# A change to a kernel

A Trainium2 kernel in raw Bass. Each change is traced through the code before it is run; then its result is given, and at the end why.

## The inputs

The reference program's inputs, by name, type and shape:

~~~text
x: float32 [6250, 256]
src: int32 [100000]
dst: int32 [100000]
edge_type_16: int32 [100000]
edge_weight: float32 [100000]
edge_weight1: float32 [100000, 1]
L0_gnn_weight: float32 [256, 256]
L0_gnn_bias: float32 [256]
L1_gnn_weight: float32 [16, 256, 256]
L1_gnn_gate_weight: float32 [16, 256, 1]
L2_gnn_W: float32 [256, 256]
L2_gnn_att: float32 [1, 4, 128]
L2_gnn_b: float32 [256]
L3_gnn_W: float32 [256, 8, 32]
L3_gnn_att_src: float32 [8, 32]
L3_gnn_att_dst: float32 [8, 32]
L3_gnn_bias: float32 [256]
~~~

## The kernel

This version passes the check below. Parts that the changes do not touch are left out, as marked.

~~~python
from contextlib import ExitStack, contextmanager
import concourse.bass as bass
from concourse import mybir
F32 = mybir.dt.float32
I32 = mybir.dt.int32
BF16 = mybir.dt.bfloat16
ALU = mybir.AluOpType
ACT = mybir.ActivationFunctionType
AX = mybir.AxisListType
RMAX = bass.bass_isa.ReduceOp.max
P = 128
N, E, F, R = 6250, 100000, 256, 16
NT = (N + P - 1) // P
NP = NT * P
LAST = N - (NT - 1) * P
# ... lines 16 to 18 left out
NSR = SC * P
# ... lines 20 to 23 left out
H = 8
C = F // H
W = F + 2 * H
# ... lines 27 to 29 left out
class Chain:
    def __init__(self, eng, sem, n=0):
        self.eng, self.sem, self.n = eng, sem, n
    def __call__(self, ins):
        self.n = self.n + 1
        ins.then_inc(self.sem, 1)
        self.eng.wait_ge(self.sem, self.n)
@contextmanager
def semaphores(nc, prefix):
    held = []
    def sem(name):
        held.append(nc.alloc_semaphore(name=prefix + name))
        return held[-1]
    yield sem
    nc.clear_and_free_semaphores(held)
    nc.all_engine_barrier()
def freed(eng, sem, value):
    if not isinstance(value, int) or value > 0:
        eng.wait_ge(sem, value)
# ... lines 49 to 63 left out
    _, values = nc.values_load_multi_w_load_instructions(
        t["tile_row"][0:1, span(b * G, G)], engines=(eng.engine,), min_val=0, max_val=NT - 1,
        skip_runtime_bounds_check_because="a step's tile counts at most NT - 1 tile ends")
# ... lines 67 to 74 left out
def flat(ap):
    return ap.rearrange("a b -> (a b)")
def prepare(nc, t, ins):
    ctx = ExitStack()
    with ctx:
        def sb(name, shape, dt=F32):
            return ctx.enter_context(nc.sbuf_tensor("prep_" + name, shape, dt))
        sem = ctx.enter_context(semaphores(nc, "prep_"))
# ... lines 83 to 98 left out
        here, before = sb("here", [P, NSR]), sb("before", [P, NSR])
# ... lines 100 to 102 left out
        ps = [ctx.enter_context(nc.psum_tensor(f"prep_ps{i}", [P, 1024], F32)) for i in range(2)]
# ... lines 104 to 111 left out
        with nc.Block() as block:
# ... lines 113 to 168 left out
            def _(pool):
# ... lines 170 to 184 left out
                nc.gpsimd.affine_select(out=t["ident"][:, :], in_=t["ident"][:, :], compare_op=ALU.not_equal, fill=1.0,
                                        base=0, pattern=[[-1, P]], channel_multiplier=1).then_inc(s["consts"], 1)
                nc.gpsimd.affine_select(out=t["earlier"][:, :], in_=t["ones"][:, :], compare_op=ALU.is_gt, fill=0.0,
                                        base=0, pattern=[[-1, P]], channel_multiplier=1).then_inc(s["consts"], 1)
                v = t["valid"][:, (NT - 1) * H:NT * H]
                nc.gpsimd.affine_select(out=v, in_=v, compare_op=ALU.is_ge, fill=-BIG,
                                        base=LAST - 1, pattern=[[0, H]], channel_multiplier=-1).then_inc(s["consts"], 1)
# ... lines 192 to 199 left out
            def _(dve):
# ... lines 201 to 237 left out
                for k in range(FIELDS):
                    dve.wait_ge(s["turned"], k + 1)
                    v = t["edges"][:, :, k]
                    nc.vector.tensor_copy(v[:, 0:512], ps[k % 2][:, 0:512]).then_inc(s["taken"], 1)
                    nc.vector.tensor_copy(v[:, 512:NSR], ps[k % 2][:, 512:NSR]).then_inc(s["taken"], 1)
            @block.tensor
            def _(pe):
                pe.wait_ge(s["ready_t"], 1)
                nb = NB // BP
                nc.tensor.matmul(pc[:, 0:NT - 1], t["ones"][0:nb, :], count[0:nb, :], start=True, stop=True).then_inc(s["counted"], 1)
                pe.wait_ge(s["steps_ready"], 1)
                nc.tensor.transpose(pc[0:SC, 256:256 + P], tile_of[:, :], t["ident"][:, :]).then_inc(s["tile_t"], 1)
                pe.wait_ge(s["split_min"], 2)
                pe.wait_ge(s["tile_c"], 1)
                for k in range(2):
                    freed(pe, s["split_t"], k)
                    nc.tensor.transpose(pc[0:SC, 384:384 + P], split[:, k, :], t["ident"][:, :]).then_inc(s["split_p"], 1)
                pe.wait_ge(s["ready_t"], 2)
                for k in range(FIELDS):
                    if k >= 2:
                        pe.wait_ge(s["taken"], 2 * (k - 1))
                    for c in range(SC):
                        last = nc.tensor.transpose(ps[k % 2][:, c * P:(c + 1) * P], rows[k][:, c, :], t["ident"][:, :])
# ... lines 261 to 267 stand in the diff
        def sb(n, shape, dt=F32):
            return ctx.enter_context(nc.sbuf_tensor(name + n, shape, dt))
# ... lines 270 to 276 stand in the diff
            w = sb("w", [P, 2, F])
        stats = sb("stats", [P, NT, 6])
        mean, diff, var, std = (sb(n, [P, NT]) for n in ("mean", "diff", "var", "std"))
        rstd, shift = sb("rstd", [P, NT]), sb("shift", [P, NT])
        eps = sb("eps", [P, 1])
        h = sb("h", [P, 2, F])
        hT = sb("hT", [P, 2, 2, P])
        pT = [ctx.enter_context(nc.psum_tensor(name + f"pT{i}", [P, 512], F32)) for i in range(2)]
        if layer == 1:
            gate_w, gate, msg = sb("gate_w", [P, 2, R]), sb("gate", [P, 2, R]), sb("msg", [P, 2, R, F])
            pm = [ctx.enter_context(nc.psum_tensor(name + f"pm{i}", [P, 512], F32)) for i in range(4)]
            pg = [ctx.enter_context(nc.psum_tensor(name + f"pg{i}", [P, 512], F32)) for i in range(2)]
        else:
            pm = [ctx.enter_context(nc.psum_tensor(name + f"pm{i}", [P, 512], F32)) for i in range(2)]
# ... lines 291 to 297 stand in the diff
        weights_in, eps_set, chain, stat_done = sem("weights_in"), sem("eps_set"), sem("chain"), sem("stat_done")
        var_ready, std_ready, scale_ready = sem("var_ready"), sem("std_ready"), sem("scale_ready")
        normed, turned, copied, prod, taken, written = (both(n) for n in ("normed", "turned", "copied", "prod", "taken", "written"))
# ... lines 301 to 307 stand in the diff
                second(it, 0)
                first(it + 1, 0)
                second(it, 1)
            first(0, 0)
            pair(0)
            with eng.Fori(1, NT // 2) as it:
                pair(it)
            second(NT // 2, 0)
        def pipeline_two(eng, first, between, second):
            def pair(it, last=False):
# ... lines 318 to 320 left out
                if not last:
# ... lines 322 to 330 left out
            pair(NT // 2 - 1, last=True)
            second(NT // 2, 0)
        with nc.Block() as block:
            @block.sync
            def _(sp):
                if layer == 1:
                    for c in range(2):
                        sp.dma_start(w[:, c, :].rearrange("p (r o) -> p r o", r=R),
                                     ins[weight][:, c * P:(c + 1) * P, :].rearrange("r p o -> p r o")).then_inc(weights_in, 16)
                    with nc.allow_non_contiguous_dma(reason="small gate weights"):
# ... lines 341 to 356 stand in the diff
                        for slot in range(4):
                            sp.wait_ge(emptied[slot], it * 4 + (2 * par + 2))
                        sp.dma_start(t["msg_table"].rearrange("(r t p) f -> t p r f", r=R, p=P)[at(i)].rearrange("a p r f -> (a p) r f"),
                                     msg[:, par, :, :]).then_inc(written[par], 16)
                    if attention:
                        sp.wait_ge(scored[par], it + 1)
                        sp.dma_start(t["head_table"].rearrange("(t p) f -> t p f", p=P)[at(i)].rearrange("a p f -> (a p) f"),
                                     row[:, par, 0:F + H]).then_inc(written[par], 16)
                if layer == 0:
                    sp.wait_ge(zero_set, 1)
                    for a in t["sums"]:
                        sp.dma_start(a.rearrange("(t p) f -> p t f", p=P), zero[:, :].unsqueeze(1).to_broadcast([P, NT + 1, F])).then_inc(written[0], 16)
                    sp.wait_ge(written[0], 16 * K0)
                if layer:
                    store(0, 0)
                    store(0, 1)
                    with sp.Fori(1, NT // 2) as it:
                        store(it, 0)
                        store(it, 1)
# ... lines 376 to 381 stand in the diff
                act.wait_ge(var_ready, 1)
                nc.scalar.activation(std[:, :], var[:, :], ACT.Sqrt, bias=eps[:, 0:1]).then_inc(std_ready, 1)
                act.wait_ge(scale_ready, 1)
                def norm(it, par):
                    i = it * 2 + par
                    freed(act, turned[par], it)
                    nc.scalar.activation(h[:, par, :], t["x"][:, at(i), :].rearrange("p a f -> p (a f)"), ACT.Relu,
                                         bias=shift[:, at(i)], scale=rstd[:, at(i)]).then_inc(normed[par], 1)
                def copy(it, par):
                    freed(act, prod[par], it)
                    act.wait_ge(turned[par], it + 1)
                    nc.scalar.copy(hT[:, par, :, :].rearrange("p c n -> p (c n)"), pT[par][:, 0:F]).then_inc(copied[par], 1)
                def take(it, par):
                    i = it * 2 + par
                    if layer == 1:
                        act.wait_ge(gate_prod[par], it + 1)
                        freed(act, written[par], it * 16)
                        nc.scalar.activation(gate[:, par, :], pg[par][:, 0:R], ACT.Sigmoid).then_inc(taken[par], 1)
                        act.wait_ge(taken[par], it + 1)
                        for p in range(1, pairs, 2):
                            slot = p % 4
                            act.wait_ge(filled[slot], it * 4 + (2 * par + p // 4 + 1))
                            for r in range(2):
                                last = nc.scalar.activation(msg[:, par, 2 * p + r, :], pm[slot][:, r * F:(r + 1) * F], ACT.Copy,
                                                            scale=gate[:, par, 2 * p + r:2 * p + r + 1])
                            last.then_inc(emptied[slot], 1)
                        return
                    act.wait_ge(prod[par], it + 1)
# ... lines 410 to 417 left out
            def _(dve):
# ... lines 419 to 422 left out
                with dve.Fori(0, NT // 7) as c:
                    for k in range(7):
                        i = c * 7 + k
                        nc.vector.bn_stats(stats[:, at(i), :].rearrange("p a s -> p (a s)"),
                                           t["x"][:, at(i), :].rearrange("p a f -> p (a f)")).then_inc(stat_done, 1)
                dve.wait_ge(stat_done, NT)
                link(nc.vector.tensor_tensor(mean[:, :], stats[:, :, 1], stats[:, :, 4], ALU.add))
                link(nc.vector.tensor_tensor(diff[:, :], stats[:, :, 1], stats[:, :, 4], ALU.subtract))
                link(nc.vector.tensor_tensor(var[:, :], stats[:, :, 2], stats[:, :, 5], ALU.add))
                link(nc.vector.tensor_tensor(diff[:, :], diff[:, :], diff[:, :], ALU.mult))
                link(nc.vector.tensor_scalar_mul(diff[:, :], diff[:, :], 0.25))
                nc.vector.scalar_tensor_tensor(var[:, :], var[:, :], 1.0 / F, diff[:, :], ALU.mult, ALU.add).then_inc(var_ready, 1)
                dve.wait_ge(std_ready, 1)
                link(nc.vector.reciprocal(rstd[:, :], std[:, :]))
                nc.vector.scalar_tensor_tensor(shift[:, :], mean[:, :], -0.5, rstd[:, :], ALU.mult, ALU.mult).then_inc(scale_ready, 1)
                dve.wait_ge(weights_in, 16 * (4 if layer == 1 else n_weights))
                def copy(it, par):
                    if layer == 1:
                        freed(dve, filled[3], it * 4 + (2 * par - 2))
                    else:
                        freed(dve, prod[par], it)
                    dve.wait_ge(turned[par], it + 1)
                    nc.vector.tensor_copy(hT[:, par, :, :].rearrange("p c n -> p (c n)"), pT[par][:, 0:F]).then_inc(copied[par], 1)
                def finish(it, par):
                    i = it * 2 + par
                    if layer == 1:
                        dve.wait_ge(taken[par], it + 1)
                        for p in range(0, pairs, 2):
                            slot = p % 4
                            dve.wait_ge(filled[slot], it * 4 + (2 * par + p // 4 + 1))
                            nc.vector.tensor_tensor(msg[:, par, 2 * p:2 * p + 2, :], pm[slot][:, :].rearrange("p (r f) -> p r f", r=2),
                                                    gate[:, par, 2 * p:2 * p + 2].unsqueeze(2).to_broadcast([P, 2, F]), ALU.mult).then_inc(emptied[slot], 1)
# ... lines 455 to 484 stand in the diff
                def turn(it, par):
                    pe.wait_ge(normed[par], it + 1)
                    freed(pe, copied[par], it)
                    for c in range(2):
                        last = nc.tensor.transpose(pT[par][:, c * P:(c + 1) * P], h[:, par, c * P:(c + 1) * P], t["ident"][:, :])
                    last.then_inc(turned[par], 1)
                def multiply(it, par):
                    pe.wait_ge(copied[par], it + 1)
                    if layer != 1:
                        freed(pe, taken[par], it)
                        for c in range(2):
                            last = nc.tensor.matmul(pm[par][:, 0:F], hT[:, par, c, :], w[:, c, :], start=c == 0, stop=c == 1)
                        last.then_inc(prod[par], 1)
                        return
                    freed(pe, taken[par], it)
                    for c in range(2):
                        last = nc.tensor.matmul(pg[par][:, 0:R], hT[:, par, c, :], gate_w[:, c, :], start=c == 0, stop=c == 1)
                    last.then_inc(gate_prod[par], 1)
                    for p in range(pairs):
                        slot = p % 4
                        freed(pe, emptied[slot], it * 4 + (2 * par + p // 4))
                        for c in range(2):
                            last = nc.tensor.matmul(pm[slot][:, :], hT[:, par, c, :], w[:, c, p * 2 * F:(p + 1) * 2 * F], start=c == 0, stop=c == 1)
                        last.then_inc(filled[slot], 1)
                pipeline(pe, turn, multiply)
def scatter_edges(nc, t, ins):
    name = "e0_"
    ctx = ExitStack()
    with ctx:
        def sb(n, shape, dt=F32):
            return ctx.enter_context(nc.sbuf_tensor(name + n, shape, dt))
        sem = ctx.enter_context(semaphores(nc, name))
        def both(n):
            return [sem(n + "0"), sem(n + "1")]
        srow = sb("srow", [P, 2, G, P])
        stage = sb("stage", [P, 2, G, FIELDS])
        S, M = sb("S", [P, 2, G, P]), sb("M", [P, 2, G, P])
        SM = sb("SM", [P, 2, G, P])
# ... lines 523 to 525 left out
        p_sm = [ctx.enter_context(nc.psum_tensor(name + f"psm{i}", [P, 4, P], F32)) for i in range(2)]
        p_sum = [ctx.enter_context(nc.psum_tensor(name + f"psum{i}", [P, 2, F], F32)) for i in range(4)]
        rows_in = both("rows_in")
        added = [sem(f"added{k}") for k in range(K0)]
        chain, pace, made, indexed = (sem(n) for n in ("chain", "pace", "made", "indexed"))
        sm_done, sm_copied, sum_done, sum_copied = (sem(n) for n in ("sm_done", "sm_copied", "sum_done", "sum_copied"))
        LINKS = 4
        with nc.Block() as block:
            @block.sync
            def _(sp):
                def load(it, u):
                    b = it * 2 + u
                    freed(sp, made, b - 1)
                    sp.dma_start(srow[:, u, :, :].rearrange("p g e -> p (g e)"),
                                 flat(t["src_step"][span(b * G, G), :]).partition_broadcast(P)).then_inc(rows_in[u], 16)
                batches(sp, load, 2)
            @block.vector
            def _(dve):
                def batch(it, u):
# ... lines 545 to 554 left out
                    for g in range(G):
                        last = nc.vector.scalar_tensor_tensor(unused[:, g, :], srow[:, u, g, :], stage[:, u, g, SRC:SRC + 1],
# ... lines 557 to 582 left out
                                                    t["agg"][:, bass.ds(tile[g], 1), 0:F].rearrange("p a f -> p (a f)"), start=True, stop=True)
# ... lines 584 to 615 left out
    TC = 7
    ctx = ExitStack()
    with ctx:
        part = ctx.enter_context(nc.sbuf_tensor("f0_part", [P, 2, K0, TC, F], F32))
        bias = ctx.enter_context(nc.sbuf_tensor("f0_bias", [P, F], F32))
        sem = ctx.enter_context(semaphores(nc, "f0_"))
        bias_in, parts_in, part_used, chain = sem("bias_in"), [sem("parts_in0"), sem("parts_in1")], sem("part_used"), sem("chain")
        with nc.Block() as block:
            @block.sync
            def _(sp):
                sp.dma_start(bias[:, :], ins["L0_gnn_bias"].partition_broadcast(P)).then_inc(bias_in, 16)
                for c in range(NT // TC):
                    freed(sp, part_used, c - 1)
                    for k in range(K0):
                        rows = t["sums"][k][c * TC * P:(c + 1) * TC * P, :]
                        sp.dma_start(part[:, c % 2, k, :, :], rows.rearrange("(t p) f -> p t f", p=P)).then_inc(parts_in[c % 2], 16)
            @block.vector
            def _(dve):
                link = Chain(dve, chain)
                dve.wait_ge(bias_in, 16)
                for c in range(NT // TC):
                    x, some = t["x"][:, c * TC:(c + 1) * TC, :], part[:, c % 2]
                    link(nc.vector.tensor_tensor(x, x, bias[:, :].unsqueeze(1).to_broadcast([P, TC, F]), ALU.add))
                    dve.wait_ge(parts_in[c % 2], (c // 2 + 1) * 16 * K0)
                    link(nc.vector.tensor_tensor(some[:, 0:2], some[:, 0:2], some[:, 2:4], ALU.add))
                    link(nc.vector.tensor_tensor(some[:, 0], some[:, 0], some[:, 1], ALU.add))
                    nc.vector.tensor_tensor(x, x, some[:, 0], ALU.add).then_inc(part_used, 1)
def relation_edges(nc, t, ins):
    name = "e1_"
    ctx = ExitStack()
    with ctx:
        def sb(n, shape, dt=F32):
            return ctx.enter_context(nc.sbuf_tensor(name + n, shape, dt))
        sem = ctx.enter_context(semaphores(nc, name))
        U = 4
        stage = sb("stage", [P, 2, G, FIELDS])
        S = sb("S", [P, 2, G, P])
        index = sb("index", [P, U, G], I32)
        rows = sb("rows", [P, U, G, F])
        p_sum = [ctx.enter_context(nc.psum_tensor(name + f"psum{i}", [P, 2, F], F32)) for i in range(4)]
# ... lines 656 to 660 left out
            def _(pool):
                def batch(it, u):
                    b = it * U + u
                    pool.wait_ge(indexed, b + 1)
                    freed(pool, sum_done, (b - (U - 1)) * 4)
                    pool.sem_inc(pace, 1)
                    for g in range(G):
                        nc.gpsimd.indirect_dma_start(rows[:, u, g, :], None, t["msg_table"][:, :],
                                                     bass.IndirectOffsetOnAxis(ap=index[:, u, g:g + 1], axis=0)).then_inc(gathered[u][g], 16)
                batches(pool, batch, U)
# ... lines 671 to 697 left out
                        row = t["agg"][:, bass.ds(tile[g], 1), 0:F].rearrange("p a f -> p (a f)")
# ... lines 699 to 712 left out
            def _(pe):
                def batch(it, u):
                    b = it * U + u
                    pe.wait_ge(made, b + 1)
                    for g in range(G):
                        if g % 2 == 0:
                            freed(pe, added, ((b - 1) * G + (g + 2)) * 2)
                        pe.wait_ge(gathered[u][g], it * 16 + 16)
                        last = nc.tensor.matmul(p_sum[g // 2][:, g % 2, :], S[:, u % 2, g, :], rows[:, u, g, :], start=True, stop=True)
                        if g % 2:
                            last.then_inc(sum_done, 1)
                batches(pe, batch, U)
def attention_edges(nc, t, ins, layer):
    name = f"a{layer}_"
    leaky = layer == 3
    ctx = ExitStack()
    with ctx:
        def sb(n, shape, dt=F32):
            return ctx.enter_context(nc.sbuf_tensor(name + n, shape, dt))
        def bank(n):
            return ctx.enter_context(nc.psum_tensor(name + n, [P, 512], F32))
        sem = ctx.enter_context(semaphores(nc, name))
        U = 4
        HG = H * G
        J = G + 1
        HJ = H * J
# ... lines 739 to 747 left out
        turned = sb("turned", [P, 2, H, J])
        up, top = sb("up", [HJ, P]), sb("top", [HJ, P])
# ... lines 750 to 757 left out
        scale = sb("scale", [P, H])
# ... lines 759 to 774 left out
        with nc.Block() as block:
            @block.sync
            def _(sp):
                def load(it, u):
                    b = it * U + u
                    freed(sp, s["scanned"], b - 1)
                    sp.dma_start(new_dst[:, u % 2, :], t["flag_rows"][span(b, 1)].rearrange("a h g e -> (a h g) e")).then_inc(new_in[u % 2], 16)
                    if leaky:
                        freed(sp, s["st_made"], b)
                        sp.dma_start(loc_row[:, :], flat(t["loc_step"][span(b * G, G), :]).partition_broadcast(P)).then_inc(loc_in, 16)
                batches(sp, load, U)
            @block.gpsimd
            def _(pool):
                nc.gpsimd.memset(rows[:, :, :, F:W], 0.0).then_inc(s["rows_set"], 1)
                pool.wait_ge(s["rows_set"], 1)
                def batch(it, u):
                    b = it * U + u
                    pool.wait_ge(s["indexed"], b + 1)
                    for g in range(G):
                        freed(pool, s["sum_done"], (b - U) * G + (g + 1))
                        pool.sem_inc(s["pace"], 1)
                        nc.gpsimd.indirect_dma_start(rows[:, u, g, 0:F + H], None, t["head_table"][:, :],
                                                     bass.IndirectOffsetOnAxis(ap=index[:, u, g:g + 1], axis=0)).then_inc(gathered[u], 16)
                batches(pool, batch, U)
# ... lines 799 to 922 left out
                        nc.vector.tensor_tensor(here, v, tops, ALU.subtract).then_inc(s["z_ready"], 1)
                        dve.wait_ge(s["raised"], b + 1)
                        nc.vector.tensor_tensor(z[0:1, 0, HG:], z[0:1, 0, HG:], top0, ALU.subtract).then_inc(s["z_ready"], 1)
# ... lines 926 to 943 left out
                    nc.vector.tensor_tensor(z[0:1, 0, HG:], z[0:1, 0, HG:], z[0:1, 1, HG:], ALU.min).then_inc(s["z_ready"], 1)
                    dve.wait_ge(s["z_ready"], b * 2 + 1)
                    nc.vector.tensor_tensor(z[:, 0, :], z[:, 0, :], z[:, 1, :], ALU.subtract).then_inc(s["z_ready"], 1)
# ... lines 947 to 962 left out
                        here = t["agg"][:, bass.ds(tile[g], 1), :].rearrange("p a f -> p (a f)")
# ... lines 964 to 970 left out
                            nc.vector.tensor_tensor(here[:, V], here[:, V], scale[:, :], ALU.mult).then_inc(s["old_scaled"], 1)
# ... lines 972 to 1030 left out
            def _(pe):
                def turn(it, u):
                    pe.wait_ge(s["packed"], it * U + u + 1)
                    pe.sem_inc(s["turn_pace"], 1)
                    nc.tensor.transpose(p_turn, turned[:, u % 2, :, :].rearrange("p h g -> p (h g)"), t["ident"][:, :]).then_inc(s["turned"], 1)
                def dst_scores(it, u, tile):
# ... lines 1037 to 1040 left out
                    for g in range(G):
                        last = nc.tensor.matmul(p_a[:, g * 3 * H:(g + 1) * 3 * H], ST[:, g * P:(g + 1) * P],
# ... lines 1043 to 1048 left out
                    nc.tensor.transpose(p_last, up[:, P - 1:P], t["ident"][0:HJ, 0:HJ])
                    nc.tensor.transpose(p_first, top[:, 0:1], t["ident"][0:HJ, 0:HJ]).then_inc(s["ends_turned"], 1)
# ... lines 1051 to 1054 left out
                    nc.tensor.transpose(p_carried[:, 0:1], flat1(join_up[:, u % 2, :, :]), t["ident"][0:1, 0:1])
                    nc.tensor.transpose(p_carried[:, 1:2], join_down[:, 1:HJ + 1], t["ident"][0:1, 0:1]).then_inc(s["carried_done"], 1)
# ... lines 1057 to 1060 left out
                    nc.tensor.transpose(p_top, top[:, :], t["ident"][0:HJ, 0:HJ]).then_inc(s["top_done"], 1)
# ... lines 1062 to 1075 left out
                def batch(it, u):
# ... lines 1077 to 1088 left out
                    if exists(b + 3):
                        turn(*ahead(it, u, 3))
                turn(0, 0)
                if leaky:
                    pe.wait_ge(s["split_off"], 5)
                for u in range(2):
                    turn_ends(0, u)
                    turn_joined(0, u)
                    if leaky:
                        dst_scores(0, u, tiles_of(nc, pe, t, u))
# ... lines 1099 to 1174 stand in the diff
    with ctx:
        bias = ctx.enter_context(nc.sbuf_tensor("f3_bias", [P, F], F32))
        inv = ctx.enter_context(nc.sbuf_tensor("f3_inv", [P, NT, H], F32))
        sem = ctx.enter_context(semaphores(nc, "f3_"))
        bias_in, chain, finished, stored = sem("bias_in"), sem("chain"), sem("finished"), sem("stored")
        with nc.Block() as block:
            @block.sync
            def _(sp):
                sp.dma_start(bias[:, :], ins["L3_gnn_bias"].partition_broadcast(P)).then_inc(bias_in, 16)
                for c in range(NT // TC):
                    sp.wait_ge(finished, c + 1)
                    full = min(TC, NT - 1 - c * TC)
                    rows = slice(c * TC * P, (c * TC + full) * P)
                    sp.dma_start(out[rows, :].rearrange("(t p) f -> p t f", p=P), t["x"][:, c * TC:c * TC + full, :]).then_inc(stored, 16)
                sp.dma_start(out[(NT - 1) * P:N, :], t["x"][0:LAST, NT - 1, :]).then_inc(stored, 16)
                sp.wait_ge(stored, 16 * (NT // TC + 1))
            @block.vector
            def _(dve):
                link = Chain(dve, chain)
                link(nc.vector.tensor_scalar_add(inv[:, :, :], t["agg"][:, :, F:F + H], 1e-16))
                link(nc.vector.reciprocal(inv[:, :, :], inv[:, :, :]))
                dve.wait_ge(bias_in, 16)
                for c in range(NT // TC):
                    some = slice(c * TC, (c + 1) * TC)
                    feats, x = t["agg"][:, some, 0:F], t["x"][:, some, :]
                    by_head = feats.rearrange("p t (h c) -> p t h c", h=H)
                    link(nc.vector.tensor_tensor(by_head, by_head, inv[:, some, :].unsqueeze(3).to_broadcast([P, TC, H, C]), ALU.mult))
                    link(nc.vector.tensor_tensor(feats, feats, bias[:, :].unsqueeze(1).to_broadcast([P, TC, F]), ALU.add))
                    nc.vector.scalar_tensor_tensor(x, feats, 0.0, x, ALU.max, ALU.add).then_inc(finished, 1)
def program(nc, ins, out):
    ctx = ExitStack()
    with ctx:
        def sb(name, shape, dt=F32):
            return ctx.enter_context(nc.sbuf_tensor(name, shape, dt))
        def dram(name, shape, dt=F32):
            return nc.dram_tensor(name, shape, dt, kind="Internal").ap()
        t = {
# ... lines 1212 to 1216 left out
            "ones": sb("ones", [P, P]), "ident": sb("ident", [P, P]), "earlier": sb("earlier", [P, P]),
# ... lines 1218 to 1226 left out
        t["agg"] = sb("agg", [P, NT, W])
        t["dst_score"], t["src_score"] = sb("dst_score", [P, NT, H]), sb("src_score", [P, NT, H])
        t["msg_table"] = dram("msg_table", (R * NP, F))
        t["sums"] = [dram(f"sums{k}", (NP + P, F)) for k in range(K0)]
        t["head_table"] = dram("head_table", (NP, F + H))
        prepare(nc, t, ins)
        nodes(nc, t, ins, 0)
        scatter_edges(nc, t, ins)
        finish_scatter(nc, t, ins)
        nodes(nc, t, ins, 1)
# ... lines 1237 to 1244 stand in the diff
          "L1_gnn_weight", "L1_gnn_gate_weight", "L2_gnn_W", "L2_gnn_att", "L2_gnn_b", "L3_gnn_W",
          "L3_gnn_att_src", "L3_gnn_att_dst", "L3_gnn_bias"]
def kernel(**inputs):
    import numpy as np
    import concourse.bacc as bacc
    from concourse.bass_utils import run_bass_kernel_spmd
    nc = bacc.Bacc("TRN2", target_bir_lowering=False, num_devices=1)
    arrays, ins = {}, {}
    for name in INPUTS:
        a = np.ascontiguousarray(inputs[name])
        arrays[f"in_{name}"] = a
        ins[name] = nc.dram_tensor(f"in_{name}", a.shape, mybir.dt.from_np(a.dtype), kind="ExternalInput").ap()
    out = nc.dram_tensor("result", (N, F), F32, kind="ExternalOutput").ap()
    program(nc, ins, out)
    return run_bass_kernel_spmd(nc, [arrays], core_ids=[0]).results[0]["result"]
~~~

## The check

Each version is built for the chip and then run in the instruction-level simulator with its race detector on. The run must end, and the outputs must be finite and agree with the reference within bounds. A version can fail by a data race, a semaphore race, a deadlock, NaN or inf, wrong values, a read of memory that it has not written, or a refusal by the build. The simulator fills memory that was never written with NaN and refuses most reads of bytes that still belong to an earlier tile.

## Change 1, to the kernel above

~~~diff
--- before.py
+++ after.py
@@ -261,7 +261,7 @@
                     last.then_inc(s["turned"], 1)
 def nodes(nc, t, ins, layer):
     name = f"n{layer}_"
-    attention = layer >= 2
+    attention = layer == 2
     pairs = R // 2 if layer == 1 else 0
     ctx = ExitStack()
     with ctx:
@@ -270,7 +270,7 @@
         sem = ctx.enter_context(semaphores(nc, name))
         def both(n):
             return [sem(n + "0"), sem(n + "1")]
-        weight = {0: "L0_gnn_weight", 1: "L1_gnn_weight", 2: "L2_gnn_W", 3: "L3_gnn_W"}[layer]
+        weight = {0: "L0_gnn_weight", 1: "L1_gnn_weight", 2: "L2_gnn_W"}[layer]
         if layer == 1:
             w = t["agg"][:, :, :].rearrange("p t f -> p (t f)")[:, 0:2 * R * F].rearrange("p (c o) -> p c o", c=2)
         else:
@@ -291,7 +291,8 @@
         if layer == 0:
             zero, zero_set = sb("zero", [P, F]), sem("zero_set")
         if attention:
-            heads = 4 if layer == 2 else H
+            heads = 4
+            bias, bias_in, biased = sb("bias", [P, F]), sem("bias_in"), sem("biased")
             att = sb("att", [P, 2, F])
             row = sb("row", [P, 2, W])
             act_h, weighed, score = sb("act_h", [P, F]), sb("weighed", [P, 2, F]), sb("score", [P, 2, H])
@@ -301,7 +302,7 @@
         gate_prod, scored = both("gate_prod"), both("scored")
         filled = [sem(f"filled{i}") for i in range(4)]
         emptied = [sem(f"emptied{i}") for i in range(4)]
-        n_weights = {0: 1, 1: 2, 2: 3, 3: 3}[layer]
+        n_weights = {0: 1, 1: 2, 2: 3}[layer]
         def pipeline(eng, first, second):
             def pair(it):
                 first(it, 1)
@@ -341,16 +342,13 @@
                         for c in range(2):
                             sp.dma_start(gate_w[:, c, :], ins["L1_gnn_gate_weight"][:, c * P:(c + 1) * P, 0].rearrange("r p -> p r")).then_inc(weights_in, 16)
                 else:
-                    src = ins[weight] if layer != 3 else ins[weight].rearrange("f h d -> f (h d)")
-                    sp.dma_start(w[:, :, :], src.rearrange("(c p) o -> p c o", p=P)).then_inc(weights_in, 16)
+                    sp.dma_start(w[:, :, :], ins[weight].rearrange("(c p) o -> p c o", p=P)).then_inc(weights_in, 16)
                 if layer == 2:
                     a = ins["L2_gnn_att"]
                     for k in range(2):
                         sp.dma_start(att[:, k, :].rearrange("p (h d) -> p h d", h=4),
                                      a[0, :, k * 64:(k + 1) * 64].partition_broadcast(P)).then_inc(weights_in, 16)
-                if layer == 3:
-                    for k, n in enumerate(("L3_gnn_att_src", "L3_gnn_att_dst")):
-                        sp.dma_start(att[:, k, :], flat(ins[n]).partition_broadcast(P)).then_inc(weights_in, 16)
+                    sp.dma_start(bias[:, :], ins["L2_gnn_b"].partition_broadcast(P)).then_inc(bias_in, 16)
                 def store(it, par):
                     i = it * 2 + par
                     if layer == 1:
@@ -376,6 +374,15 @@
                     store(NT // 2, 0)
                     sp.wait_ge(written[0], 16 * (NT // 2 + 1))
                     sp.wait_ge(written[1], 16 * (NT // 2))
+            if attention:
+                @block.gpsimd
+                def _(pool):
+                    pool.wait_ge(bias_in, 16)
+                    for i in range(NT):
+                        pool.wait_ge(normed[i % 2], i // 2 + 1)
+                        last = nc.gpsimd.tensor_tensor(t["x"][:, i, :], t["x"][:, i, :], bias[:, :], ALU.add)
+                    last.then_inc(biased, 1)
+                    pool.wait_ge(biased, 1)
             @block.scalar
             def _(act):
                 act.wait_ge(eps_set, 1)
@@ -455,30 +462,27 @@
                     if attention:
                         dve.wait_ge(taken[par], it + 1)
                         feats = row[:, par, 0:F]
-                        base = 5 if layer == 2 else 3
-                        k0 = (it * 2 + par) * base + n_links
+                        k0 = (it * 2 + par) * 5 + n_links
                         k = 0
                         def step(ins_):
                             nonlocal k
                             k += 1
                             ins_.then_inc(chain, 1)
                             dve.wait_ge(chain, k0 + k)
-                        if layer == 2:
-                            step(nc.vector.scalar_tensor_tensor(act_h[:, :], feats, 0.2, feats, ALU.mult, ALU.max))
-                            feats = act_h[:, :]
+                        step(nc.vector.scalar_tensor_tensor(act_h[:, :], feats, 0.2, feats, ALU.mult, ALU.max))
+                        feats = act_h[:, :]
                         step(nc.vector.tensor_tensor(weighed[:, :, :], feats.unsqueeze(1).to_broadcast([P, 2, F]), att[:, :, :], ALU.mult))
                         step(nc.vector.reduce_sum(score[:, :, 0:heads], weighed[:, :, :].rearrange("p k (h d) -> p k h d", h=heads), AX.X))
                         rep = H // heads
                         dup = [score[:, k_, 0:heads].unsqueeze(2).to_broadcast([P, heads, rep]) for k_ in range(2)]
                         here = at(i)
                         nc.vector.tensor_copy(t["dst_score"][:, here, :].rearrange("p a (h r) -> p (a h) r", r=rep), dup[1]).then_inc(chain, 1)
-                        if layer == 2:
-                            nc.vector.tensor_copy(t["src_score"][:, here, :].rearrange("p a (h r) -> p (a h) r", r=rep), dup[0]).then_inc(chain, 1)
+                        nc.vector.tensor_copy(t["src_score"][:, here, :].rearrange("p a (h r) -> p (a h) r", r=rep), dup[0]).then_inc(chain, 1)
                         nc.vector.tensor_copy(row[:, par, F:F + H].rearrange("p (h r) -> p h r", r=rep), dup[0]).then_inc(scored[par], 1)
                 n_links = link.n
                 pipeline(dve, (lambda it, par: None) if attention else copy, finish)
                 if attention:
-                    dve.wait_ge(chain, n_links + NT * (5 if layer == 2 else 3))
+                    dve.wait_ge(chain, n_links + NT * 5)
             @block.tensor
             def _(pe):
                 pe.wait_ge(weights_in, 16 * (4 if layer == 1 else n_weights))
@@ -1099,76 +1103,187 @@
                     turn_maxima(0, u)
                     turn(0, u + 1)
                 batches(pe, batch, U)
-def finish_global(nc, t, ins):
+def middle(nc, t, ins):
+    TC = 7
+    NC = NT // TC
+    RR = 4
     ctx = ExitStack()
     with ctx:
         def sb(n, shape, dt=F32):
-            return ctx.enter_context(nc.sbuf_tensor("f2_" + n, shape, dt))
-        sem = ctx.enter_context(semaphores(nc, "f2_"))
-        h = sb("h", [P, NT, F])
-        bias = sb("bias", [P, F])
+            return ctx.enter_context(nc.sbuf_tensor("m_" + n, shape, dt))
+        def bank(n):
+            return ctx.enter_context(nc.psum_tensor("m_" + n, [P, 512], F32))
+        sem = ctx.enter_context(semaphores(nc, "m_"))
+        def both(n):
+            return [sem(n + "0"), sem(n + "1")]
+        old_h = sb("old_h", [P, 2, TC, F])
         m, own, q, top, low = (sb(n, [P, NT, H]) for n in ("m", "own", "q", "top", "low"))
         best, best_all, part, inv = (sb(n, [P, H]) for n in ("best", "best_all", "part", "inv"))
-        pz = ctx.enter_context(nc.psum_tensor("f2_pz", [P, 512], F32))
-        h_in, bias_in, chain, best_ready, all_ready, exp_in, exp_out, part_ready, z_ready = (
-            sem(n) for n in ("h_in", "bias_in", "chain", "best_ready", "all_ready", "exp_in", "exp_out", "part_ready", "z_ready"))
+        w, att, folded = sb("w", [P, 2, W]), sb("att", [P, 2, F]), sb("folded", [P, 2, F])
+        stats = sb("stats", [P, 2, TC, 6])
+        mean, diff, var, std = (sb(n, [P, TC]) for n in ("mean", "diff", "var", "std"))
+        rstd, shift, eps = sb("rstd", [P, NT]), sb("shift", [P, NT]), sb("eps", [P, 1])
+        h, hT, row = sb("h", [P, 2, F]), sb("hT", [P, 2, 2, P]), sb("row", [P, RR, W])
+        pz = bank("pz")
+        pT, pm = [bank(f"pT{i}") for i in range(2)], [bank(f"pm{i}") for i in range(2)]
+        names = ["chain", "best_ready", "all_ready", "exp_in", "exp_out", "part_ready", "z_ready", "own_set", "old_scaled", "old_used",
+                 "w_in", "att_in", "folds", "folds_set", "eps_set", "stat_done", "var_ready", "std_ready", "scale_ready", "dst_set"]
+        s = {n: sem(n) for n in names}
+        h_in = both("h_in")
+        normed, turned, copied, prod, taken = (both(n) for n in ("normed", "turned", "copied", "prod", "taken"))
+        stored = [sem(f"stored{k}") for k in range(RR)]
         everywhere = [P, NT, H]
+        head_rows = t["head_table"].rearrange("(t p) f -> p t f", p=P)
+        def chunk(c):
+            return slice(c * TC, (c + 1) * TC)
         with nc.Block() as block:
             @block.sync
             def _(sp):
-                sp.dma_start(h[:, :, :], t["head_table"].rearrange("(t p) f -> p t f", p=P)[:, :, 0:F]).then_inc(h_in, 16)
-                sp.dma_start(bias[:, :], ins["L2_gnn_b"].partition_broadcast(P)).then_inc(bias_in, 16)
+                def load(c):
+                    freed(sp, s["old_used"], c - 1)
+                    sp.dma_start(old_h[:, c % 2, :, :], head_rows[:, chunk(c), 0:F]).then_inc(h_in[c % 2], 16)
+                load(0)
+                sp.dma_start(w[:, :, 0:F], ins["L3_gnn_W"].rearrange("f h d -> f (h d)").rearrange("(c p) o -> p c o", p=P)).then_inc(s["w_in"], 16)
+                for k, n in enumerate(("L3_gnn_att_src", "L3_gnn_att_dst")):
+                    sp.dma_start(att[:, k, :], flat(ins[n]).partition_broadcast(P)).then_inc(s["att_in"], 16)
+                load(1)
+                for i in range(NT):
+                    if i % TC == TC - 1 and i // TC + 2 < NC:
+                        load(i // TC + 2)
+                    sp.wait_ge(taken[i % 2], i // 2 + 1)
+                    sp.dma_start(head_rows[:, i, :], row[:, i % RR, 0:F + H]).then_inc(stored[i % RR], 16)
+                for k in range(RR):
+                    sp.wait_ge(stored[k], 16 * ((NT - k + RR - 1) // RR))
             @block.vector
             def _(dve):
-                link = Chain(dve, chain)
+                link = Chain(dve, s["chain"])
                 agg, x = t["agg"], t["x"]
                 den, tail = agg[:, :, F:F + H], agg[:, :, F + H:W]
+                def by_head(x_):
+                    return x_.rearrange("p t (h c) -> p t h c", h=H)
+                heads = [P, TC, H, C]
+                def spread(some):
+                    return some.unsqueeze(3).to_broadcast(heads)
                 link(nc.vector.tensor_scalar(m[:, :, :], den, 0.0, -BIG, ALU.is_equal, ALU.mult))
                 link(nc.vector.tensor_tensor(m[:, :, :], m[:, :, :], tail, ALU.add))
                 link(nc.vector.tensor_tensor(top[:, :, :], m[:, :, :], t["src_score"][:, :, :], ALU.max))
                 link(nc.vector.tensor_tensor(m[:, :, :], m[:, :, :], top[:, :, :], ALU.subtract))
-                nc.vector.tensor_tensor(own[:, :, :], t["src_score"][:, :, :], top[:, :, :], ALU.subtract).then_inc(exp_in, 1)
+                nc.vector.tensor_tensor(own[:, :, :], t["src_score"][:, :, :], top[:, :, :], ALU.subtract).then_inc(s["exp_in"], 1)
                 link(nc.vector.tensor_tensor(q[:, :, :], top[:, :, :], t["dst_score"][:, :, :], ALU.add))
                 link(nc.vector.tensor_tensor(q[:, :, :], q[:, :, :], t["valid"][:, :].rearrange("p (t h) -> p t h", h=H), ALU.add))
-                nc.vector.tensor_reduce(best[:, :], q[:, :, :].rearrange("p t h -> p h t"), AX.X, ALU.max).then_inc(best_ready, 1)
-                dve.wait_ge(all_ready, 1)
-                nc.vector.tensor_tensor(q[:, :, :], q[:, :, :], best_all[:, :].unsqueeze(1).to_broadcast(everywhere), ALU.subtract).then_inc(exp_in, 1)
-                dve.wait_ge(exp_out, 3)
+                nc.vector.tensor_reduce(best[:, :], q[:, :, :].rearrange("p t h -> p h t"), AX.X, ALU.max).then_inc(s["best_ready"], 1)
+                nc.vector.memset(eps[:, :], 1e-5).then_inc(s["eps_set"], 1)
+                dve.wait_ge(s["w_in"], 16)
+                dve.wait_ge(s["att_in"], 32)
+                for c in range(2):
+                    link(nc.vector.tensor_tensor(folded[:, :, :], w[:, c, 0:F].unsqueeze(1).to_broadcast([P, 2, F]), att[:, :, :], ALU.mult))
+                    link(nc.vector.reduce_sum(w[:, c, F:W].rearrange("p (k h) -> p k h", k=2), folded[:, :, :].rearrange("p k (h d) -> p k h d", h=H), AX.X))
+                nc.vector.memset(low[:, 0, 0:1], 0.0).then_inc(s["folds_set"], 1)
+                dve.wait_ge(s["all_ready"], 1)
+                nc.vector.tensor_tensor(q[:, :, :], q[:, :, :], best_all[:, :].unsqueeze(1).to_broadcast(everywhere), ALU.subtract).then_inc(s["exp_in"], 1)
+                dve.wait_ge(s["exp_out"], 3)
+                dve.wait_ge(s["folds_set"], 1)
                 link(nc.vector.tensor_tensor(low[:, :, :], den, m[:, :, :], ALU.mult))
                 link(nc.vector.tensor_tensor(low[:, :, :], low[:, :, :], own[:, :, :], ALU.add))
                 link(nc.vector.tensor_tensor(low[:, :, :], low[:, :, :], q[:, :, :], ALU.mult))
-                nc.vector.reduce_sum(part[:, :], low[:, :, :].rearrange("p t h -> p h t"), AX.X).then_inc(part_ready, 1)
-                dve.wait_ge(z_ready, 1)
+                nc.vector.reduce_sum(part[:, :], low[:, :, :].rearrange("p t h -> p h t"), AX.X).then_inc(s["part_ready"], 1)
+                dve.wait_ge(s["z_ready"], 1)
                 link(nc.vector.reciprocal(inv[:, :], pz[:, 0:H]))
                 link(nc.vector.tensor_tensor(q[:, :, :], q[:, :, :], inv[:, :].unsqueeze(1).to_broadcast(everywhere), ALU.mult))
+                nc.vector.tensor_tensor(own[:, :, :], own[:, :, :], q[:, :, :], ALU.mult).then_inc(s["own_set"], 1)
                 link(nc.vector.tensor_tensor(m[:, :, :], m[:, :, :], q[:, :, :], ALU.mult))
-                link(nc.vector.tensor_tensor(own[:, :, :], own[:, :, :], q[:, :, :], ALU.mult))
-                def by_head(x_):
-                    return x_.rearrange("p t (h c) -> p t h c", h=H)
-                heads = [P, NT, H, C]
-                feats = agg[:, :, 0:F]
-                dve.wait_ge(h_in, 16)
-                dve.wait_ge(bias_in, 16)
-                link(nc.vector.tensor_tensor(by_head(feats), by_head(feats), m[:, :, :].unsqueeze(3).to_broadcast(heads), ALU.mult))
-                link(nc.vector.tensor_tensor(by_head(h[:, :, :]), by_head(h[:, :, :]), own[:, :, :].unsqueeze(3).to_broadcast(heads), ALU.mult))
-                link(nc.vector.tensor_tensor(h[:, :, :], h[:, :, :], feats, ALU.add))
-                link(nc.vector.tensor_tensor(h[:, :, :], h[:, :, :], bias[:, :].unsqueeze(1).to_broadcast([P, NT, F]), ALU.add))
-                link(nc.vector.tensor_tensor(x[:, :, :], x[:, :, :], h[:, :, :], ALU.add))
+                for c in range(NC):
+                    some = chunk(c)
+                    feats, xs, st = agg[:, some, 0:F], x[:, some, :], stats[:, c % 2, :, :]
+                    link(nc.vector.tensor_tensor(by_head(feats), by_head(feats), spread(m[:, some, :]), ALU.mult))
+                    link(nc.vector.tensor_tensor(xs, xs, feats, ALU.add))
+                    dve.wait_ge(s["old_scaled"], c + 1)
+                    nc.vector.tensor_tensor(xs, xs, old_h[:, c % 2, :, :], ALU.add).then_inc(s["old_used"], 1)
+                    dve.wait_ge(s["old_used"], c + 1)
+                    for k in range(TC):
+                        nc.vector.bn_stats(st[:, k, :], x[:, c * TC + k, :]).then_inc(s["stat_done"], 1)
+                    dve.wait_ge(s["stat_done"], (c + 1) * TC)
+                    freed(dve, s["std_ready"], c)
+                    link(nc.vector.tensor_tensor(diff[:, :], st[:, :, 1], st[:, :, 4], ALU.subtract))
+                    nc.vector.tensor_tensor(mean[:, :], st[:, :, 1], st[:, :, 4], ALU.add)
+                    link(nc.vector.tensor_tensor(var[:, :], st[:, :, 2], st[:, :, 5], ALU.add))
+                    link(nc.vector.scalar_tensor_tensor(diff[:, :], diff[:, :], 0.25, diff[:, :], ALU.mult, ALU.mult))
+                    nc.vector.scalar_tensor_tensor(var[:, :], var[:, :], 1.0 / F, diff[:, :], ALU.mult, ALU.add).then_inc(s["var_ready"], 1)
+                    dve.wait_ge(s["std_ready"], c + 1)
+                    link(nc.vector.reciprocal(rstd[:, some], std[:, :]))
+                    nc.vector.scalar_tensor_tensor(shift[:, some], mean[:, :], -0.5, rstd[:, some], ALU.mult, ALU.mult).then_inc(s["scale_ready"], 1)
             @block.gpsimd
             def _(pool):
-                pool.wait_ge(best_ready, 1)
-                nc.gpsimd.partition_all_reduce(best_all[:, :], best[:, :], P, RMAX).then_inc(all_ready, 1)
+                pool.wait_ge(s["best_ready"], 1)
+                nc.gpsimd.partition_all_reduce(best_all[:, :], best[:, :], P, RMAX).then_inc(s["all_ready"], 1)
+                pool.wait_ge(s["own_set"], 1)
+                def scale_old(c):
+                    pool.wait_ge(h_in[c % 2], 16 * (c // 2 + 1))
+                    old = old_h[:, c % 2, :, :].rearrange("p t (h c) -> p t h c", h=H)
+                    nc.gpsimd.tensor_tensor(old, old, own[:, chunk(c), :].unsqueeze(3).to_broadcast([P, TC, H, C]), ALU.mult).then_inc(s["old_scaled"], 1)
+                scale_old(0)
+                scale_old(1)
+                for c in range(NC):
+                    for i in range(c * TC, (c + 1) * TC):
+                        pool.wait_ge(taken[i % 2], i // 2 + 1)
+                        nc.gpsimd.tensor_copy(t["dst_score"][:, i, :], row[:, i % RR, F + H:W]).then_inc(s["dst_set"], 1)
+                        if i == c * TC and c + 2 < NC:
+                            scale_old(c + 2)
+                pool.wait_ge(s["dst_set"], NT)
             @block.scalar
             def _(act):
-                act.wait_ge(exp_in, 1)
-                nc.scalar.activation(m[:, :, :], m[:, :, :], ACT.Exp).then_inc(exp_out, 1)
-                nc.scalar.activation(own[:, :, :], own[:, :, :], ACT.Exp).then_inc(exp_out, 1)
-                act.wait_ge(exp_in, 2)
-                nc.scalar.activation(q[:, :, :], q[:, :, :], ACT.Exp).then_inc(exp_out, 1)
+                act.wait_ge(s["exp_in"], 1)
+                nc.scalar.activation(m[:, :, :], m[:, :, :], ACT.Exp).then_inc(s["exp_out"], 1)
+                nc.scalar.activation(own[:, :, :], own[:, :, :], ACT.Exp).then_inc(s["exp_out"], 1)
+                act.wait_ge(s["exp_in"], 2)
+                nc.scalar.activation(q[:, :, :], q[:, :, :], ACT.Exp).then_inc(s["exp_out"], 1)
+                act.wait_ge(s["eps_set"], 1)
+                def take(i):
+                    act.wait_ge(prod[i % 2], i // 2 + 1)
+                    if i >= RR:
+                        act.wait_ge(stored[i % RR], 16 * (i // RR))
+                        act.wait_ge(s["dst_set"], i - RR + 1)
+                    nc.scalar.copy(row[:, i % RR, :], pm[i % 2][:, 0:W]).then_inc(taken[i % 2], 1)
+                def copy(i):
+                    freed(act, prod[i % 2], i // 2)
+                    act.wait_ge(turned[i % 2], i // 2 + 1)
+                    nc.scalar.copy(hT[:, i % 2, :, :].rearrange("p c n -> p (c n)"), pT[i % 2][:, 0:F]).then_inc(copied[i % 2], 1)
+                for i in range(NT):
+                    if i % TC == 0:
+                        act.wait_ge(s["var_ready"], i // TC + 1)
+                        nc.scalar.activation(std[:, :], var[:, :], ACT.Sqrt, bias=eps[:, 0:1]).then_inc(s["std_ready"], 1)
+                        act.wait_ge(s["scale_ready"], i // TC + 1)
+                    freed(act, turned[i % 2], i // 2)
+                    nc.scalar.activation(h[:, i % 2, :], t["x"][:, i, :], ACT.Relu, bias=shift[:, i:i + 1], scale=rstd[:, i:i + 1]).then_inc(normed[i % 2], 1)
+                    if i >= 1:
+                        copy(i - 1)
+                    if i >= 2:
+                        take(i - 2)
+                copy(NT - 1)
+                take(NT - 2)
+                take(NT - 1)
             @block.tensor
             def _(pe):
-                pe.wait_ge(part_ready, 1)
-                nc.tensor.matmul(pz[:, 0:H], t["ones"][:, :], part[:, :], start=True, stop=True).then_inc(z_ready, 1)
+                pe.wait_ge(s["part_ready"], 1)
+                nc.tensor.matmul(pz[:, 0:H], t["ones"][:, :], part[:, :], start=True, stop=True).then_inc(s["z_ready"], 1)
+                def turn(i):
+                    pe.wait_ge(normed[i % 2], i // 2 + 1)
+                    freed(pe, copied[i % 2], i // 2)
+                    for c in range(2):
+                        last = nc.tensor.transpose(pT[i % 2][:, c * P:(c + 1) * P], h[:, i % 2, c * P:(c + 1) * P], t["ident"][:, :])
+                    last.then_inc(turned[i % 2], 1)
+                def multiply(i):
+                    pe.wait_ge(copied[i % 2], i // 2 + 1)
+                    freed(pe, taken[i % 2], i // 2)
+                    for c in range(2):
+                        last = nc.tensor.matmul(pm[i % 2][:, 0:W], hT[:, i % 2, c, :], w[:, c, :], start=c == 0, stop=c == 1)
+                    last.then_inc(prod[i % 2], 1)
+                pe.wait_ge(s["folds_set"], 1)
+                turn(0)
+                for i in range(1, NT):
+                    turn(i)
+                    multiply(i - 1)
+                multiply(NT - 1)
 def finish_local(nc, t, ins, out):
     TC = 7
     ctx = ExitStack()
@@ -1237,8 +1352,7 @@
         relation_edges(nc, t, ins)
         nodes(nc, t, ins, 2)
         attention_edges(nc, t, ins, 2)
-        finish_global(nc, t, ins)
-        nodes(nc, t, ins, 3)
+        middle(nc, t, ins)
         attention_edges(nc, t, ins, 3)
         finish_local(nc, t, ins, out)
 INPUTS = ["x", "src", "dst", "edge_type_16", "edge_weight", "edge_weight1", "L0_gnn_weight", "L0_gnn_bias",
~~~

### Trace

1. Hunks, in order.
   - `nodes`: `attention` becomes `layer == 2`, and the layer 3 entries go from `weight` and `n_weights`.
   - `nodes` buffers: adds SBUF `bias` [P,F] and semaphores `bias_in`, `biased`; `heads` is fixed at 4.
   - `nodes` sync: one DMA of `L2_gnn_b` into `bias`.
   - `nodes` gpsimd: a new block adds `bias` to `t["x"]` in place, 49 times.
   - `nodes` vector: the layer 3 branches go; five chain increments per tile.
   - `finish_global` becomes `middle`: `old_h` (2 chunk slots), `row` (4 slots), `w`, `att`, `folded`, statistics, `h`, `hT`, banks `pz`, `pT` x2, `pm` x2, and semaphores `h_in`, `taken`, `stored`, `dst_set`, `old_scaled`, `old_used` and others.
   - `program`: calls `middle` in place of `finish_global` and `nodes(3)`.

2. The bias add in `nodes(2)`. Could Pool change x before its readers finish? `bn_stats` reads x, and `dve.wait_ge(stat_done, NT)` precedes `var_ready`. ACT then waits for `scale_ready`, reads tile i and increments `normed[i % 2]`. Pool waits for `i // 2 + 1`: 1 for i=0, 13 for i=24, 25 for i=48. Even tiles number 25 and odd tiles 24, so every wait is reachable. Both x readers precede the write. The bias has its own wait, `pool.wait_ge(bias_in, 16)`. The Trainium skill's GPSIMD reference says each Pool core takes its own 16 partitions, and an instruction completes when all eight are done. Each core finishes its earlier shares first, so `pool.wait_ge(biased, 1)` on the last add covers the earlier tiles. All operands are in SBUF, which Pool may use.

3. Chain counts in `nodes(2)`. Per tile there are three `step` calls and two copies incrementing `chain`: five. `k0 = (it * 2 + par) * 5 + n_links` and the final `n_links + NT * 5` agree. `n_weights` of 3 still means w plus two att DMAs, because the bias uses another semaphore.

4. Space in `middle`. The largest new buffer, `old_h`, takes 2*7*256*4 = 14,336 bytes, against the removed h of 49*256*4 = 50,176. The others add about 23 KiB, so the total is below the old one. Five PSUM banks are used. `pm[:, 0:W]` is 272 fp32, 1,088 bytes, inside one bank.

5. The global softmax part. m and own are written before `exp_in` 1: the last m write is linked, and own carries the increment. q is linked up to `best_ready`; the subtraction waits for `all_ready` and raises `exp_in` to 2. ACT raises `exp_out` to 3 before DVE uses them. `low[:, 0, 0:1]` is set by memset, and `folds_set` is waited before low is overwritten. Both folds are linked behind `w_in` 16 and `att_in` 32. `own_set` comes after the multiply by q, and Pool waits for it. This part reaches the chunk loop.

6. DVE chunk loop. Is `mean`, which has no increment, complete when `shift` reads it? The next instruction, `var`, is linked and waited for. The Trainium skill's PSUM page says the VectorE queue is strict FIFO, and the linked operations lie between writer and reader. `freed(dve, s["std_ready"], c)` guards var against the previous ACT read. `std` is rewritten only after the next `var_ready`, which follows the linked reciprocal. No fault here.

7. `head_table` is read in chunks and overwritten per tile. Could store i precede the load of its own chunk? Store i needs take(i), hence `scale_ready` of chunk i//7, hence `old_scaled`, hence `h_in` for that chunk. The load has landed by then.

8. Loads on SP. `load(0)` gives `h_in[0]` 16 and `load(1)` gives `h_in[1]` 16. In the loop, `if i % TC == TC - 1 and i // TC + 2 < NC` first holds at i=6 and issues `load(2)`. Before that, SP must pass `sp.wait_ge(taken[i % 2], i // 2 + 1)` for i=0 to 5. At i=5 this is `taken[1] >= 3`, reached only by take(1), take(3) and take(5). So `load(2)` needs take(5).

9. Pool in its loop. `scale_old(0)` and `scale_old(1)` pass with `h_in` at 16 each. At c=0, i=0, Pool waits for `taken[0] >= 1`, copies into dst_score and raises `dst_set` to 1. Then `if i == c * TC and c + 2 < NC` holds (0 == 0, 2 < 7), so `scale_old(2)` runs. It waits for `h_in[0] >= 16 * (2 // 2 + 1)` = 32. That value comes only from `load(2)`.

10. ACT in `take`. For i=4: `stored[0] >= 16` and `dst_set >= 1`, both reachable. For i=5: `stored[1] >= 16` is reachable through the store of tile 1, but `act.wait_ge(s["dst_set"], i - RR + 1)` is `dst_set >= 2`. The second increment is the copy of tile 1, which stands after `scale_old(2)` in Pool's stream.

11. Do these three waits form a cycle, or does a route lead around it? ACT at take(5) waits for Pool's copy of tile 1. Pool waits in `scale_old(2)` for `load(2)`. SP at i=5 waits for take(5) before it can reach `load(2)`. `dst_set` is incremented nowhere else, `h_in[0]` has no other DMA, and `taken[1]` has no other increment. A different DMA or engine speed cannot change this order of waits.

12. Does execution get as far as take(5)? Tiles 0 to 6 need only chunk 0 statistics, which need `old_scaled` 1. take(5) comes in the ACT loop at i=7, after `if i % TC == 0` waits for `var_ready` 2. Chunk 1 needs `old_scaled` 2, which Pool raised before its loop. `load(1)` was issued before SP's loop. So ACT reaches take(5), and stops there with `dst_set` at 1.

13. Remaining places. `load(2)` itself would need `old_used >= 1`, which DVE gives early. PE overwrites `pT` after `copied` and `pm` after `taken`; these close. The row slots wait for both store and dst copy, which is race-free but is the edge that joins the cycle.

14. Weighing: races and values close on the printed lines up to this point. The cycle SP at tile 5, ACT at take(5), Pool at `scale_old(2)` is certain on every schedule. The forecast is a deadlock in `middle`, before tile 5 is taken.

Verdict before the run: it deadlocks (chance of passing: 3 in 100).

### Result

The version deadlocked.

~~~text
DeadlockException: Deadlock detected!
simulate(): machine quiescent with 27 timeline(s) still parked — deadlock:
  core 0 I-11029: parked on SemWait { wait: SyncWait { sync_type: semaphore, id: 131, ant_name: Some("m_taken1"), wait_mode: sem_ge_imm, wait_value: Some(3), wait_reg: None }, receive_overhead_ns: 0 }
  core 0 I-11237: parked on SemWait { wait: SyncWait { sync_type: semaphore, id: 108, ant_name: Some("m_old_scaled"), wait_mode: sem_ge_imm, wait_value: Some(3), wait_reg: None }, receive_overhead_ns: 7 }
  core 0 I-11384: parked on SemWait { wait: SyncWait { sync_type: semaphore, id: 120, ant_name: Some("m_h_in0"), wait_mode: sem_ge_imm, wait_value: Some(32), wait_reg: None }, receive_overhead_ns: 35 }
[cut]
~~~

## Trying a fix

Step 11 found this cycle: `m_taken1` at 3 is SP at tile 5, `m_h_in0` at 32 is Pool in `scale_old(2)`, and `m_old_scaled` at 3 is DVE held behind it. SP's load must precede its wait on the chunk's first tile, which keeps Pool's early scaling.

~~~diff
--- before.py
+++ after.py
@@ -1149,5 +1149,5 @@
                 load(1)
                 for i in range(NT):
-                    if i % TC == TC - 1 and i // TC + 2 < NC:
+                    if i % TC == 0 and i // TC + 2 < NC:
                         load(i // TC + 2)
                     sp.wait_ge(taken[i % 2], i // 2 + 1)
~~~

At tile 7c, SP now issues `load(c + 2)` before it waits for that tile. The load needs `old_used` at c + 1, which DVE gives after `old_scaled` c + 1, from a load issued two chunks earlier. Five loads remain, for c from 0 to 4, and the slot is still guarded. No buffer grows. The remaining risk is a race or wrong value later in `middle` or in attention 3, which the deadlock hid. Chance of passing: 88 in 100.

The patched version passed the check.

The run confirms that the order of waits closes in the simulator; the patched version was not run on a chip. The patch cures the fault and gives up no part of the change.

"must precede its wait on the chunk's first tile" is too strict. Tiles 0 to 4 can be taken with `dst_set` at 1, so `load(2)` need only precede SP's wait on tile 5. Moving Pool's `scale_old(c + 2)` a few tiles later would also serve. The try's "from a load issued two chunks earlier" holds for c from 2; for c of 0 and 1 the load is `load(0)` or `load(1)`, issued before SP's loop.

## Why change 1 failed

The deciding rule comes from the code: each engine's waits stand in program order, and every increment that the waits of the cycle still lack stands behind another of those waits. Before the change, `finish_global` read all of `head_table` with one DMA that waited for nothing, and `nodes` with layer 3 rewrote it only afterwards, so no load stood behind a store. A chip would hang too; the Trainium skill's page on debugging hangs lists an unsatisfiable set of semaphore waits as a cause.

The trace in hindsight. Steps 8 to 11 decided it, and recounted they hold. Step 12 is borne out by DVE's place: chunk 1 had passed and DVE stood at chunk 2. One figure in step 4 is loose: the 23 KiB counts `m`, `own`, `q`, `top`, `low` and the small [P, H] tiles, which `finish_global` already had. The other new buffers add about 15 KiB, so its conclusion on space stands. ACT's own wait is not in the printed part of the message, so that link rests on the code. The pass of the patched version agrees with the closures of steps 2 to 7 as far as the simulator checks them.

To carry over. When a change feeds a ring from one queue and drains it on another that also waits for prefetched data, write out each engine's waits in order for the first chunk. Check that the prefetch is issued before any wait that needs ring slots freed behind the prefetch's own consumer.
